# A change to a kernel

A Trainium2 kernel in raw Bass. Each change is traced through the code before it is run; then its result is given, and at the end why.

## The inputs

The reference program's inputs, by name, type and shape:

~~~text
x: float32 [32, 128, 128]
cond_1024: float32 [32, 128]
L0_cond_W: float32 [128, 256]
L0_cond_b: float32 [128]
L0_cond_alpha: float32 [128]
L0_attn_Wq: float32 [128, 128]
L0_attn_bq: float32 [128]
L0_attn_Wk: float32 [128, 128]
L0_attn_bk: float32 [128]
L0_attn_Wv: float32 [128, 128]
L0_attn_bv: float32 [128]
L0_attn_Wo: float32 [128, 128]
L0_attn_bo: float32 [128]
L0_attn_rel_k_emb: float32 [257, 8]
L0_attn_rel_v_emb: float32 [257, 8]
L0_cond2_Wx: float32 [128, 128]
L0_cond2_Wh: float32 [128, 128]
L0_cond2_b: float32 [128]
L0_ffn_router_w: float32 [8, 128]
L0_ffn_expert_w1: float32 [8, 512, 128]
L0_ffn_expert_b1: float32 [8, 512]
L0_ffn_expert_w2: float32 [8, 128, 512]
L0_ffn_expert_b2: float32 [8, 128]
~~~

## The kernel

This version passes the check below. Parts that the changes do not touch are left out, as marked.

~~~python
from contextlib import ExitStack
import concourse.bass as bass
from concourse import mybir
F32 = mybir.dt.float32
U32 = mybir.dt.uint32
I32 = mybir.dt.int32
ALU = mybir.AluOpType
ACT = mybir.ActivationFunctionType
AX = mybir.AxisListType
P = 128
B = 32
T = 128
D = 128
H = 16
DH = D // H
QUAD = 4
NHG = H // QUAD
BANK = 512
E = 8
FF = 512
FC = FF // P
TC = BANK // B
NCH = T // TC
JT = BANK // P
GB = 4
NG = B // GB
N = B * T
NT = N // P
CAP = N + P
NS = 71
NULL = NS - 2 * N // P
MT = NT + 1
REL = 2 * T - 1
LOWEST = -3.0e38
def build(nc, a):
    with ExitStack() as ctx:
        def sb(name, shape, dt=F32):
            return ctx.enter_context(nc.sbuf_tensor(name, shape, dt))
        def sem(name):
            return ctx.enter_context(nc.semaphore(name))
        s2_dram = nc.dram_tensor("s2_scratch", (H * B, T, T), F32).ap()
# ... lines 42 to 54 left out
        OT = q_all[:].rearrange("p b t -> p (b t)").rearrange("p (t b) -> p t b", b=B)
        xT = k_all[:].rearrange("p b t -> p (b t)").rearrange("p (t b) -> p t b", b=B)
        TOT = hs[:].rearrange("p t b -> p (t b)").rearrange("p (b h d) -> p b h d", h=H, d=DH)
        att = ctx.enter_context(ExitStack())
        def sba(name, shape, dt=F32):
            return att.enter_context(nc.sbuf_tensor(name, shape, dt))
        KB = [sba(f"KB{i}", [P, QUAD, QUAD, T]) for i in range(2)]
        HH = H // 2
        RING = 4
# ... lines 64 to 67 left out
        def sbs(name, shape, dt=F32):
            return scan.enter_context(nc.sbuf_tensor(name, shape, dt))
# ... lines 70 to 75 left out
        RK = sbs("RK", [P, REL])
        QD = [sbs(f"QD{i}", [P, QUAD, QUAD, B]) for i in range(3)]
        SETS = 4
        stage = [sbs(f"s2stage{i}", [P, NHG, QUAD, T]) for i in range(SETS)]
        banks = ctx.enter_context(nc.psum_tensor("banks", [P, 8 * BANK], F32))
        ps = [banks[:, i * BANK:(i + 1) * BANK] for i in range(8)]
# ... lines 82 to 109 left out
        VG = B // 4
        parts = ((0, 1), (1, 3), (3, 4))
        PARTS = len(parts)
        NQ = T // QUAD
        LATE = 9
        def state(t):
            return hs[:, t, :] if t >= 0 else h0[:]
        def relk_window(j, t):
            return RK[32 * j:32 * j + 32, T - 1 - t:2 * T - 1 - t]
        def load_keys(sp, g):
            for h in range(QUAD):
                sp.dma_start(KB[g % 2][h::QUAD, h], k_all[h::QUAD, 4 * g:4 * g + 4, :]).then_inc(s_kb[g % 2], 16)
        s2_in = s2_dram.rearrange("(h p r) q k -> q h p r k", h=H, r=2)
        def load_relative(sp, U):
            b, half = U // 2, U % 2
            src = s2_in[:, b % H:b % H + 1, half * HH:(half + 1) * HH, b // H:b // H + 1, :]
            sp.dma_start(s2t[U % RING][:], src.rearrange("q a p r k -> q (a p r) k")).then_inc(s_s2l[U % RING], 16)
        def values(pe, g, bank):
            for j in range(4):
                mm = pe.matmul(ps[bank][:, j * D:(j + 1) * D], hs[:, :, 4 * g + j], wv[:], start=True, stop=True)
            mm.then_inc(s_vps, 1)
        def copy_values(dve, g, bank):
            dve.wait_ge(s_vps, g + 1)
            dve.tensor_tensor(V9[:, 4 * g:4 * g + 4, :, 0:DH], ps[bank][:].rearrange("p (b h d) -> p b h d", b=4, d=DH),
                              bv_bc[:].rearrange("p (h d) -> p h d", d=DH).unsqueeze(1).broadcast_to([P, 4, H, DH]),
                              ALU.add).then_inc(s_vf, 1)
        def quad(G):
            return slice(QUAD * G, QUAD * G + QUAD)
        with nc.Block() as block:
# ... lines 139 to 171 left out
            def _(pe):
                pe.wait_ge(s_scan_in, 16 * 4)
                def column_products(bank, lo, hi, w, moving, first, last):
                    for c in range(QUAD):
                        at = slice(32 * c, 32 * c + 32)
                        mm = pe.matmul(ps[bank][at, lo:hi], w[:, at], moving, start=first, stop=last,
                                       tile_position=(0, 32 * c), skip_group_check=True)
                    return mm
                def project(w, bank, G):
                    return column_products(bank, 0, QUAD * B, w, hs[:, quad(G), :], True, True)
                def input_sums(G):
                    if G == 0 or G == QUAD:
                        pe.wait_ge(s_x[G // QUAD], 16)
                    column_products(G % 2, 0, QUAD * B, wz, xT1[:, quad(G), :], True, False)
                def query_sums(G):
                    if G == 0:
                        pe.wait_ge(s_att_in, 16 * 4)
                    else:
                        pe.wait_ge(s_qf, G)
                    project(wq, 2, G).then_inc(s_qps, 1)
                def key_sums(G):
                    if G:
                        pe.wait_ge(s_kf, G)
                    project(wk, 3, G).then_inc(s_kps, 1)
# ... lines 196 to 211 left out
                for t in range(T):
                    SG, k = t // QUAD, t % QUAD
                    G = SG - 2
# ... lines 215 to 250 left out
                def copy_keys(G):
                    act.wait_ge(s_kps, G + 1)
                    act.activation(k_all[:, :, quad(G)].rearrange("p b t -> p t b"),
                                   ps[3][:, 0:QUAD * B].rearrange("p (t b) -> p t b", b=B), ACT.Identity,
                                   bias=cols[:, 3:4]).then_inc(s_kf, 1)
# ... lines 256 to 267 left out
                def copy_last(G):
                    act.wait_ge(s_s2, G + 1)
                    act.wait_ge(s_s2w[G % SETS], 16 * (G // SETS))
                    for j in (2, 3):
                        op = act.activation(stage[G % SETS][:, j].rearrange("p q k -> p (q k)"), ps[4 + j][:], ACT.Copy)
                    op.then_inc(s_s2e, 1)
# ... lines 274 to 283 left out
            def _(dve):
                dve.wait_ge(s_scan_in, 16 * 4)
                dve.tensor_scalar(leak[:], cols[:, 1:2], -1.0, 1.0, ALU.mult, ALU.add).then_inc(s_leak, 1)
                def copy_queries(G):
                    sums = ps[2][:, 0:QUAD * B].rearrange("p (t b) -> p t b", b=B)
                    dve.wait_ge(s_qps, G + 1)
                    dve.tensor_scalar(q_all[:, :, quad(G)].rearrange("p b t -> p t b"), sums, cols[:, 2:3], None,
                                      ALU.add).then_inc(s_qf, 1)
                def copy_scores(G, x):
                    if x == 0:
                        dve.wait_ge(s_s2, G + 1)
                        if G >= SETS:
                            dve.wait_ge(s_s2w[G % SETS], 16 * (G // SETS))
                    lo, hi = parts[x]
                    dve.tensor_copy(stage[G % SETS][:, lo:hi].rearrange("p g q k -> p (g q k)"),
                                    banks[:, (4 + lo) * BANK:(4 + hi) * BANK]).then_inc(s_s2c, 1)
                for t in range(T):
                    SG, k = t // QUAD, t % QUAD
                    G = SG - 2
# ... lines 303 to 333 left out
                dve.tensor_copy(wf[:], ps[2][:, 0:D])
                dve.tensor_tensor(bias2[:], ps[2][:, D:D + 1], cols[:, 5:6], ALU.add).then_inc(s_wfc, 1)
            @block.gpsimd
            def _(pool):
# ... lines 338 to 341 left out
                def block_queries(G):
                    pool.wait_ge(s_qf, G + 1)
                    if G >= 3:
                        pool.wait_ge(s_s2, G - 2)
                    for h in range(QUAD if G < NQ - 1 else 2):
                        t = QUAD * (G + 1) + 1 + h // 2
                        if h % 2 == 0 and t < T:
                            pool.wait_ge(s_pre, t + 1)
                        op = pool.tensor_scalar(QD[G % 3][:, :, h, :], q_all[:, :, quad(G)].rearrange("p b t -> p t b"),
                                                mask[:, h:h + 1], None, ALU.mult)
                    op.then_inc(s_qd, 1)
# ... lines 353 to 355 left out
        def column_products(pe, bank, lo, hi, w, moving, first=True, last=True):
            for c in range(QUAD):
                at = slice(32 * c, 32 * c + 32)
                mm = pe.matmul(ps[bank][at, lo:hi], w[:, at], moving, start=first, stop=last,
                               tile_position=(0, 32 * c), skip_group_check=True)
            return mm
        def inputs_of_scan2(pe, m, w, columns, lo, n, first):
            return column_products(pe, m % 2, lo * B, (lo + n) * B, w,
                                   columns[:, m * TC + lo:m * TC + lo + n, :], first and lo == 0, False)
        with ExitStack() as st4:
            def sb4(name, shape, dt=F32):
                return st4.enter_context(nc.sbuf_tensor(name, shape, dt))
            UG = 2 * GB
            NU = NG * UG
            LEAD = 3
            PAIRS = B // 2
            QL = 32
            QJ = T // QL
            JOBS = 4
            JOB_AT = (1, 2, 3, 4)
            PIECE_AT = (5, 6, 8, 9)
            LAST_PIECE_AT = (5, 6, 7, 7)
            QPJ = QL // JOBS
            GBH = GB * H
            PT = [sb4(f"PT{i}", [P, GBH // 2, T // 2 + 1, 2, 2]) for i in range(2)]
# ... lines 381 to 411 left out
            def relative_jobs(S, odd):
                g, s = S // UG, S % UG
                return 0 if g < 1 else 2 * (min(g, NG) - 1) + (sum(x % 2 == odd and x < s for x in JOB_AT) if g < NG else 0)
            def bank6_jobs(S):
                return max(0, (S - 1) // 2) + relative_jobs(S, 1)
            def w1_copied(b):
                return bank6_jobs(2 * b + 2) + 1
            def pieces_before(S):
                return sum(UG * (g + 1) + x < S for g in range(NG - 1)
                           for x in (PIECE_AT if g < NG - 2 else LAST_PIECE_AT))
            with nc.Block() as block:
                @block.sync
                def _(sp):
                    for U in range(RING // 2, NU):
                        if U >= RING:
                            sp.wait_ge(s_add, U - RING + 1)
                        load_relative(sp, U)
                        if U % UG == UG // 2 and 0 < U // UG < NG - 1:
                            sp.wait_ge(s_s1, UG * (U // UG))
                            load_keys(sp, U // UG + 1)
                    for i in range(2):
                        sp.wait_ge(s_kb[i], NG // 2 * 16 * QUAD)
                    sp.dma_start(xT[:], a["xT"]).then_inc(s_xb, 16)
                    sp.wait_ge(s_xb, 16)
                @block.gpsimd
                def _(pool):
                    def shift(U):
                        pool.wait_ge(s_add, U + 1)
                        pool.tensor_tensor(sc[U % RING][:], sc[U % RING][:],
                                           mx[U % RING][:].unsqueeze(2).broadcast_to([P, HH, T]), ALU.subtract)\
                            .then_inc(s_sub, 1)
                    def add_value(b):
                        if b == 0:
                            pool.wait_ge(s_tot, 2)
                        pool.wait_ge(s_wn, b + 1)
                        pool.wait_ge(s_acc2, pieces_before(2 * b + 4))
                        pool.tensor_tensor(TOT[:, b], TOT[:, b], wn[b % 2][:], ALU.add).then_inc(s_acc1, 1)
                    def add_relative(n, values):
                        to = TOT[:, n % 2 * H:(n % 2 + 1) * H, n // 2, :]
                        turned = w2q[n % 2][:, :, 0:DH]
                        pool.wait_ge(s_w2t, n + 1)
                        pool.wait_ge(s_rec, n + 1)
                        pool.tensor_tensor(turned, turned, rec[:, n * H:(n + 1) * H].unsqueeze(2)
                                           .broadcast_to([P, H, DH]), ALU.mult).then_inc(s_w2n, 1)
                        pool.wait_ge(s_w2n, n + 1)
                        pool.wait_ge(s_acc1, values)
                        pool.tensor_tensor(to, to, w2q[n % 2][:, :, 0:DH], ALU.add).then_inc(s_acc2, 1)
                    def clear(i):
                        at = slice(i * B // 2, (i + 1) * B // 2)
                        pool.memset(TOT[:, at], 0.0).then_inc(s_tot, 1)
# ... lines 462 to 477 left out
                def _(pe):
                    def content_scores(b):
                        g = b // GB
                        if b % GB == 0:
                            pe.wait_ge(s_kb[g % 2], (g // 2 + 1) * (16 * QUAD))
                        if b:
                            pe.wait_ge(s_add, 2 * b)
                        for j in range(QUAD):
                            mm = pe.matmul(ps[j][:], q_all[32 * j:32 * j + 32, b, :],
                                           KB[g % 2][32 * j:32 * j + 32, :, b % GB, :], start=True, stop=True,
                                           tile_position=(32 * j, 0))
                            if j % 2:
                                mm.then_inc(s_s1, 1)
                    def turn_scores(U):
                        pe.wait_ge(s_sub, U + 1)
                        for x in range(2):
                            if U:
                                pe.wait_ge(s_exp, 2 * U - 1 + x)
                            blocked = ps[4 + x][:].rearrange("p (a q h x) -> p a h q x", a=2, h=2, x=2)
                            for j in range(4):
                                mm = pe.transpose(blocked[:, j // 2, j % 2], sc[U % RING][:, 4 * x + j, :], ident[:])
                            mm.then_inc(s_tr, 1)
                    def value_product(b):
                        S = 2 * b + 2
# ... lines 502 to 515 left out
                    def relative_product(g, k, bank):
                        for ql in range(k * QPJ, (k + 1) * QPJ):
                            for j in range(QJ):
                                q = QL * j + ql
                                mm = pe.matmul(ps[bank][32 * j:32 * j + DH, ql % QPJ * GBH:(ql % QPJ + 1) * GBH],
                                               relv[:, T - 1 - q, :], PT[g % 2][:, :, q // 2, :, q % 2],
                                               start=True, stop=True, tile_position=(0, 32 * j))
                        mm.then_inc(s_w2, 1)
                    def turn_values(b):
                        pe.wait_ge(s_e6, w1_copied(b))
                        if b == 0:
                            pe.wait_ge(s_vf, VG)
                        else:
                            pe.wait_ge(s_wn, b)
                            pe.wait_ge(s_e7, relative_jobs(2 * b + 3, 0))
                        for i in range(4):
                            mm = pe.transpose(ps[7][:, i * T:(i + 1) * T], w1e[:, i * T:(i + 1) * T], ident[:])
                        mm.then_inc(s_w1t, 1)
# ... lines 534 to 578 left out
                    def scores(U):
                        r = U % RING
                        dve.wait_ge(s_s1, U + 1)
                        dve.wait_ge(s_s2l[r], (U // RING + 1) * 16)
                        if U >= RING:
                            dve.wait_ge(s_tr, (U - RING + 1) * 2)
                        for h in range(HH):
                            op = dve.tensor_tensor_reduce(out=sc[r][:, h, :],
                                                          in0=ps[2 * (U % 2) + h // 4][:, h % 4 * T:(h % 4 + 1) * T],
                                                          in1=s2t[r][:, h, :], scale=1.0, scalar=LOWEST, op0=ALU.add,
                                                          op1=ALU.max, accum_out=mx[r][:, h:h + 1])
                        op.then_inc(s_add, 1)
                    def normalise_values(b):
                        turned = ps[7][:].rearrange("p (h r) -> p h r", r=32)
                        at = rec[:, b * H:(b + 1) * H].unsqueeze(2)
                        dve.wait_ge(s_w1t, b + 1)
                        dve.reciprocal(at, turned[:, :, DH:DH + 1]).then_inc(s_rec, 1)
                        dve.wait_ge(s_rec, b + 1)
                        if b >= 2:
                            dve.wait_ge(s_acc1, b - 1)
                        dve.tensor_tensor(wn[b % 2][:], turned[:, :, 0:DH], at.broadcast_to([P, H, DH]), ALU.mult)\
                            .then_inc(s_wn, 1)
                    def turn_relative(n):
                        if n >= 2:
                            dve.wait_ge(s_acc2, n - 1)
                        dve.transpose(w2q[n % 2][:].rearrange("p h r -> p (h r)"),
                                      w2e[:, n % GB * H:(n % GB + 1) * H, :].rearrange("p h q -> p (h q)"))\
                            .then_inc(s_w2t, 1)
# ... lines 607 to 632 left out
                    def numerators(U):
                        g, u = U // UG, U % UG
                        pairs = PT[g % 2][:, :, 0:T // 2].rearrange("p a q h x -> p a (q h x)")
                        if u == 0 and g >= 2:
                            act.wait_ge(s_w2, JOBS * (g - 1))
                        for x in range(2):
                            act.wait_ge(s_tr, 2 * U + x + 1)
                            act.activation(pairs[:, 2 * (2 * u + x):2 * (2 * u + x) + 2],
                                           ps[4 + x][:].rearrange("p (a r) -> p a r", a=2), ACT.Exp,
                                           scale=DH ** -0.5).then_inc(s_exp, 1)
                    def copy_relative(g, k, bank, done):
                        act.wait_ge(s_w2, JOBS * g + k + 1)
                        if k == 0 and g >= 1:
                            act.wait_ge(s_w2t, GB * g)
                        act.activation(w2e[:, :, k * QPJ:(k + 1) * QPJ],
                                       ps[bank][:].rearrange("p (q n) -> p n q", n=GBH), ACT.Copy).then_inc(done, 1)
# ... lines 649 to 667 left out
        SEG = NCH * E
        x1r = sb("x1r", [P, NT, D])
        xg_dram = nc.dram_tensor("expert_inputs", (E * CAP + NULL * P, D + 1), F32).ap()
        yg_dram = nc.dram_tensor("expert_outputs", (2 * N + (E + NULL) * P, D), F32).ap()
        h2 = [sb(f"h2_{i}", [P, TC, B]) for i in range(2)]
        w1a = sb("w1a", [P, E, FF + FC])
        w2all = sb("w2all", [P, E, FC * D + D])
        widths = {"rwT": E, "upper": P, "iota": E, "ebase": E, "marks": E * MT, "hops": 2 * SEG, "turns": 2,
                  "padid": E + NULL, "destf": 2 * JT, "bo": D}
# ... lines 677 to 689 left out
        cut = sb("cut", [P, E])
# ... lines 691 to 698 left out
        rows = [sb(f"rows{i}", [P, 2 * JT, D + 1]) for i in range(2)]
        slotu = [sb(f"slotu{i}", [P, 2 * JT], U32) for i in range(2)]
        top = sb("top", [P, JT, 8])
        topi = sb("topi", [P, JT, 8], U32)
        topf = sb("topf", [P, JT, 8])
        lg = sb("lg", [P, JT, E])
# ... lines 705 to 731 left out
        s_slot = sem("rows_and_slots_ready")
        s_sc = [sem(f"rows_scattered{i}") for i in range(2)]
        s_slotf = sem("slot_numbers_ready")
        s_init = sem("routing_start_values_set")
        s_tab = sem("tile_table_ready")
        s_end = sem("expert_ends_ready")
        s_val = sem("tile_values_ready")
        s_row = sem("tile_values_in_rows")
        s_fill = sem("padding_scattered")
        WEIGHTS_IN = 2 * 16 * E
        VLINKS = 20
        RX = 8
        CA = 5
        NA = 4 * RX
        NB = NS - NA
        ALINKS = 7
        TLINKS = 16
        SPREAD = 2 * RX
        assert NA <= (2 * CA * BANK - E * (P - 1)) // P and NB >= 2 * N // P + E - 1 - NA
        def tiles_until(c):
            return 2 * (max(c, CA - 1) + 1) * BANK // P + E - 1
        def before(m, j):
            return h2[m % 2][:, j - 1, :] if j else h2[1 - m % 2][:, TC - 1, :] if m else hc[:]
        def chunks(step):
            for m in range(NCH + 1):
                step(m, m < NCH, m >= 1)
        xr = [sb(f"xr{i}", [P, D + 1]) for i in range(RX)]
        yr = [sb(f"yr{i}", [P, D]) for i in range(RX)]
        xt = [sb(f"xt{i}", [P, P]) for i in range(2)]
        w1b = [sb(f"w1b{i}", [P, FF + FC]) for i in range(2)]
        w2b = [sb(f"w2b{i}", [P, FC * D + D]) for i in range(2)]
        hid = [sb(f"hid{i}", [P, FC, P]) for i in range(2)]
        s_xr = [sem(f"tile_rows_loaded{i}") for i in range(RX)]
        s_ys = [sem(f"tile_outputs_scattered{i}") for i in range(RX)]
        s_tx = sem("tile_transposed")
        s_xt = sem("tile_columns_ready")
        s_w1 = sem("first_weights_ready")
        s_up = sem("hidden_sums_ready")
        s_hid = sem("hidden_ready")
        s_dn = sem("output_sums_ready")
        s_yr = sem("tile_outputs_ready")
        s_w2r = sem("second_weights_ready")
        s_tpass = sem("gpsimd_tile_wait_passed")
        UNROLLED = SPREAD + 2 * RX
        def over_tiles(eng, step, late=None):
            for i in range(UNROLLED // RX):
                if late and i == UNROLLED // RX - 1:
                    late()
                for k in range(RX):
                    step(i, k, i * RX + k, True, True)
            with eng.Fori(UNROLLED // RX, NS // RX) as i:
                for k in range(RX):
                    step(i, k, i * RX + k, True, True)
            for k in range(RX - 1):
                i = NS // RX
                step(i, k, i * RX + k, k < RX - 2, k < RX - 3)
        RY = 4
        yb = [sb(f"yb{i}", [P, 2, JT, D]) for i in range(RY)]
        s_yb = [sem(f"expert_outputs_loaded{i}") for i in range(RY)]
        s_o0 = sem("first_choice_added")
        s_sum = sem("chunk_summed")
        s_out = sem("output_written")
        COMBINE = 50
        def loaded_behind(c):
            return max(tiles_until(c) - 1 + RX, COMBINE + 2 + 2 * c)
        def stored_behind(c):
            return COMBINE + JT * (c + 1) + RX - 2
        assert all(COMBINE + JT * c >= loaded_behind(c) - RX + 4 for c in range(NCH - 1))
        def fill(eng, e):
            end = eng.value_load(ends[0:1, e:e + 1], min_val=0, max_val=E * CAP - P)
            eng.dma_start(xg_dram[bass.ds(end, P), :], pad[:, e, :]).then_inc(s_fill, 16)
        pause = sb("pause", [P, P])
        s_pause = sem("gpsimd_paused")
        def scatter_step(c, k):
            return (c + 1) * TC + 11 + 2 * k
        behind_scan = [(NCH - 2, k) for k in range(2 * JT) if scatter_step(NCH - 2, k) >= T]
        left_over = behind_scan + [(NCH - 1, k) for k in range(2 * JT)]
        scatter_tiles = dict(zip((1, 2, 4, 5, 7, 9, 11, 13, 15, 17, 19, 21, 23), left_over, strict=True))
        assert scatter_tiles[9] == (NCH - 1, 0) and scatter_step(NCH - 3, 2 * JT - 1) < T
        with nc.Block() as block:
            @block.sync
            def _(sp):
                sp.dma_start(packed[:], a["packed"]).then_inc(s_rin, 16)
                sp.dma_start(x1r[:], a["xrow"]).then_inc(s_xrow, 16)
                sp.wait_ge(s_pad, 1)
                sp.dma_start(xg_dram[E * CAP:, :].rearrange("(n p) w -> p n w", p=P), pad[:, E:, :]).then_inc(s_null, 16)
                sp.wait_ge(s_null, 16)
                for e in range(E):
                    sp.wait_ge(s_h2, (e // 2 + 1) * TC + 1)
                    sp.dma_start(w1a[:, e], a["w1b1"][:, e]).then_inc(s_win, 16)
                    sp.dma_start(w2all[:, e], a["w2b2"][:, e]).then_inc(s_win, 16)
                sp.wait_ge(s_win, WEIGHTS_IN)
                sp.wait_ge(s_tab, ALINKS)
                for o in range(2):
                    sp.wait_ge(s_sc[o], (CA + 1 - o) // 2 * 16 * 2 * JT)
                def load(t):
                    i, k = t // RX, t % RX
                    first = sp.value_load(tab[0:1, 1, t:t + 1], min_val=0, max_val=E * CAP + (NULL - 1) * P)
                    if i:
                        sp.wait_ge(s_ys[k], i * 16)
                    sp.dma_start(xr[k][:], xg_dram[bass.ds(first, P), :]).then_inc(s_xr[k], 16)
                yin = yg_dram[0:2 * N, :].rearrange("(x c p j) d -> c x p j d", x=2, j=JT, p=P)
                rows_out = a["out"].rearrange("(c p j) d -> c p j d", j=JT, p=P)
                def load_outputs(c):
                    if c >= RY:
                        sp.wait_ge(s_sum, c - RY + 1)
                    for x in range(2):
                        sp.dma_start(yb[c % RY][:, x], yin[c, x]).then_inc(s_yb[c % RY], 16)
                def store(c, sums, lo=0, hi=JT):
                    sp.wait_ge(s_sum, sums)
                    sp.dma_start(rows_out[c][:, lo:hi], x1r[:, c * JT + lo:c * JT + hi, :]).then_inc(s_out, 16)
                for t in range(NS):
                    if t == NA:
                        sp.wait_ge(s_fill, 16 * E)
                        for o in range(2):
                            sp.wait_ge(s_sc[o], NCH // 2 * 16 * 2 * JT)
                        sp.wait_ge(s_tab, TLINKS)
                    load(t)
                    if t == SPREAD:
                        sp.wait_ge(s_end, 1)
                    if SPREAD <= t < SPREAD + E:
                        fill(sp, t - SPREAD)
                    for c in range(NCH - 1):
                        if t == loaded_behind(c):
                            load_outputs(c)
                        if t == stored_behind(c):
                            store(c, c + 1)
                for c in range(NCH - 1):
                    if stored_behind(c) >= NS and COMBINE + JT * (c + 1) < NS:
                        store(c, c + 1)
                for k in range(RX):
                    sp.wait_ge(s_ys[k], 16 * (NS // RX + (k < NS % RX)))
                load_outputs(NCH - 1)
                for c in range(NCH - 1):
                    if COMBINE + JT * (c + 1) >= NS:
                        store(c, c + 1)
                store(NCH - 1, NCH, 0, JT // 2)
                store(NCH - 1, NCH + 1, JT // 2, JT)
                sp.wait_ge(s_out, 16 * (NCH + 1))
            @block.tensor
            def _(pe):
                def step(m, scan_on, route_on):
                    r, o = m % 2, 1 - m % 2
                    if not scan_on:
                        pe.wait_ge(s_h2, T + 1)
                    if m == 1:
                        pe.wait_ge(s_init, 1)
                    for j in range(TC):
                        if scan_on:
                            t = m * TC + j
                            pe.wait_ge(s_h2, t + 1)
                            column_products(pe, r, j * B, (j + 1) * B, wh2, before(m, j), False, True).then_inc(s_r, 1)
                            if 6 <= j < 10 and m + 1 < NCH:
                                inputs_of_scan2(pe, m + 1, wx2, xT, 4 * (j - 6), 4, True)
                            if 11 <= j < 15 and m + 1 < NCH:
                                inputs_of_scan2(pe, m + 1, wf, OT, 4 * (j - 11), 4, False)
                            if j in (0, 1, 10, 15):
                                k = (0, 1, 10, 15).index(j)
                                if k == 0 and m >= 2:
                                    pe.wait_ge(s_x1r, m - 1)
                                outputs = OT[:, m * TC + 4 * k:m * TC + 4 * k + 4, :].rearrange("p t b -> p (t b)")
                                mm = column_products(pe, 6 - m % 2, k * P, (k + 1) * P, outputs, wo[:])
                                if k == JT - 1:
                                    mm.then_inc(s_y, 1)
                        if scan_on and j in (5, 9, 13):
                            if j == 5 and m == 0:
                                pe.wait_ge(s_rin, 16)
                            if j == 5 and 1 <= m < NCH - 1:
                                pe.wait_ge(s_ea, m)
                            if j == 5 and m == NCH - 1:
                                pe.wait_ge(s_tab, ALINKS)
                            logits(m, (j - 5) // JT)
                        if not route_on:
                            continue
                        c = m - 1
                        at_rt = 3 if scan_on else 6
                        def rows_of(k):
                            mm = column_products(pe, at_rt, k * P, (k + 1) * P, states(o, k), ident[:])
                            if k == JT - 1:
                                mm.then_inc(s_rt, 1)
                        if j == 1:
                            logits(c, JT - 1)
                        if j == 2:
                            pe.wait_ge(s_slot, c + 1)
                        if 2 <= j < 2 + JT:
                            if scan_on:
                                rows_of(j - 2)
                            elif j == 2:
                                for k in range(JT):
                                    rows_of(k)
                        if j == 7 and scan_on:
                            positions(c, 4, 0)
                        if j == 15 and scan_on and c == CA:
                            table_rows(0)
                def states(r, k):
                    return h2[r][:].rearrange("p t b -> p (t b)")[:, k * P:(k + 1) * P]
                def logits(c, k):
                    mm = column_products(pe, 2 if c < NCH - 1 else 7, k * E, (k + 1) * E, states(c % 2, k), rwT[:])
                    if k == JT - 1:
                        mm.then_inc(s_lg, 1)
                def positions(c, bank, lo):
                    pe.wait_ge(s_sel, c + 1)
                    chosen = both[:].rearrange("p j e -> p (j e)")
                    column_products(pe, bank, lo, lo + JT * E, upper, chosen)
                    column_products(pe, bank, lo + JT * E, lo + 2 * JT * E, ones, chosen).then_inc(s_pos, 1)
                def table_rows(n):
                    pe.wait_ge(s_val, n + 1)
                    pe.matmul(ps[7][0:32, P:3 * P], ones[:, 0:32], spread[:].rearrange("p v s -> p (v s)"), start=True,
                              stop=True, tile_position=(0, 0), skip_group_check=True).then_inc(s_row, 1)
# ... lines 941 to 943 left out
                def turn(i, k, s):
                    pe.wait_ge(s_xr[k % RX], i * 16 + 16)
                    pe.wait_ge(s_xt, s + 1)
                    pe.transpose(ps[k % 2][:, 0:P], xr[k % RX][:, 0:D], ident[:]).then_inc(s_tx, 1)
                def up(k, s):
                    pe.wait_ge(s_xt, s + 3)
                    pe.wait_ge(s_w1, s + 1)
                    pe.wait_ge(s_hid, s + 1)
                    for f in range(FC):
                        mm = pe.matmul(ps[2 + k % 2][:, f * P:(f + 1) * P], w1b[k % 2][:, f * P:(f + 1) * P], xt[k % 2][:],
                                       start=True, stop=True)
                    mm.then_inc(s_up, 1)
# ... lines 956 to 958 left out
                def step(i, k, s, has_next, has_second):
                    if has_second:
                        turn(i + (k + 2) // RX, k + 2, s + 2)
                    if has_next:
                        up(k + 1, s + 1)
                    if isinstance(s, int) and s == 4:
                        positions(NCH - 1, 7, JT * E)
                    if isinstance(s, int) and s == 12:
                        table_rows(1)
                    pe.wait_ge(s_hid, s + 3)
                    pe.wait_ge(s_w2r, s + 1)
                    pe.wait_ge(s_yr, s + 1)
                    for f in range(FC):
                        mm = pe.matmul(ps[4 + k % 2][:, 0:D], hid[k % 2][:, f, :], w2b[k % 2][:, f * D:(f + 1) * D],
                                       start=(f == 0), stop=(f == FC - 1))
                    mm.then_inc(s_dn, 1)
                over_tiles(pe, step)
            @block.scalar
            def _(act):
                act.sem_inc(s_h2, 1)
                def step(m, scan_on, route_on):
                    r = m % 2
                    for j in range(TC):
                        if scan_on:
                            t = m * TC + j
                            act.wait_ge(s_r, t + 1)
                            act.activation(h2[r][:, j, :], ps[r][:, j * B:(j + 1) * B], ACT.Tanh,
                                           bias=bias2[:]).then_inc(s_h2, 1)
                        if route_on and scan_on and j == 5:
                            act.wait_ge(s_ea, m)
                            act.activation(ex[:], lg[:], ACT.Exp).then_inc(s_eb, 1)
# ... lines 990 to 994 left out
                def gelu(k, s):
                    act.wait_ge(s_up, s + 3)
                    act.wait_ge(s_dn, s + 1)
                    for f in range(FC):
                        op = act.activation(hid[k % 2][:, f, :], ps[2 + k % 2][:, f * P:(f + 1) * P], ACT.Gelu,
                                            bias=w1b[k % 2][:, FF + f:FF + f + 1])
                    op.then_inc(s_hid, 1)
                def weights(k, s):
                    e = act.value_load(tab[0:1, 0, bass.ds(s, 1)], min_val=0, max_val=E - 1)
                    act.wait_ge(s_hid, s + 1)
                    act.wait_ge(s_up, s + 1)
                    act.activation(w1b[k % 2][:].unsqueeze(1), w1a[:, bass.ds(e, 1), :], ACT.Copy).then_inc(s_w1, 1)
                weights(0, 0)
                weights(1, 1)
                gelu(0, 0)
                def step(i, k, s, has_next, has_second):
                    if has_second:
                        weights(k, s + 2)
                    if has_next:
                        gelu(k + 1, s + 1)
                def late():
                    act.wait_ge(s_tab, TLINKS)
# ... lines 1017 to 1021 left out
            def _(pool):
                pool.wait_ge(s_rin, 16)
                pool.memset(ones[:], 1.0)
                pool.memset(pad[:, :, 0:D], 0.0)
                pool.tensor_copy(pad[:, :, D].bitcast(U32), padid[:]).then_inc(s_pad, 1)
                def step(m, scan_on, route_on):
                    if not route_on:
                        return
                    if not scan_on:
                        return
                    c = m - 1
                    pool.wait_ge(s_slot, c + 2)
                    for k in range(2 * JT):
                        if scatter_step(c, k) < T:
                            pool.wait_ge(s_h2, scatter_step(c, k) + 1)
                            scatter(c, k)
                def scatter(c, k):
                    o = c % 2
                    pool.indirect_dma_start(xg_dram, bass.IndirectOffsetOnAxis(slotu[o][:, k:k + 1], 0),
                                            rows[o][:, k, :], None).then_inc(s_sc[o], 16)
                chunks(step)
                rests = [0]
                def rest():
                    rests[0] += 1
                    pool.memset(pause[:], 0.0).then_inc(s_pause, 1)
                    pool.wait_ge(s_pause, rests[0])
                def step(i, k, s, has_next, has_second):
                    pool.wait_ge(s_yr, s + 3)
                    pool.sem_inc(s_tpass, 1)
                    pool.indirect_dma_start(yg_dram, bass.IndirectOffsetOnAxis(xr[k][:, D:].bitcast(U32), 0),
                                            yr[k][:], None).then_inc(s_ys[k], 16)
                    if isinstance(s, int) and s in scatter_tiles:
                        c, n = scatter_tiles[s]
                        if (c, n) == (NCH - 1, 0):
                            pool.wait_ge(s_slot, NCH + 1)
                        rest()
                        scatter(c, n)
                        rest()
                over_tiles(pool, step)
            @block.vector
            def _(dve):
                dve.sem_inc(s_slot, 1)
                dve.wait_ge(s_rin, 16)
                dve.wait_ge(s_pad, 1)
                for i, at in enumerate((E, SEG)):
                    dve.memset(jumps[i][:, :, at:], 0.0)
                dve.tensor_copy(offs[:, 0, :], ebase[:]).then_inc(s_init, 1)
                dve.wait_ge(s_init, 1)
                def add_rows(m):
                    at = x1r[:, m * JT:(m + 1) * JT, :]
                    dve.tensor_tensor(at, at, bo_bc[:].unsqueeze(1).broadcast_to([P, JT, D]), ALU.add).then_inc(s_bo, 1)
                    dve.wait_ge(s_y, m + 1)
                    dve.wait_ge(s_bo, m + 1)
                    dve.tensor_tensor(at, ps[6 - m % 2][:].rearrange("p (j d) -> p j d", d=D), at, ALU.add).then_inc(s_x1r, 1)
                n = [0]
                def tlink(op):
                    n[0] += 1
                    op.then_inc(s_tab, 1)
                    dve.wait_ge(s_tab, n[0])
                def count(out, lo, op, link):
                    link(dve.tensor_tensor(gt[:, :, lo:], offs[:, 0, :].unsqueeze(2).broadcast_to([P, E, MT - lo]),
                                           marks[:, :, lo:], op))
                    link(dve.tensor_reduce(out, gt[:, :, lo:], AX.X, ALU.add))
                def tile_values(i):
                    tlink(dve.tensor_reduce(value[:], jumps[i][:], AX.X, ALU.add))
                    dve.tensor_tensor(spread[:], ident[:].unsqueeze(1).broadcast_to([P, 2, P]),
                                      value[:].unsqueeze(2).broadcast_to([P, 2, P]), ALU.mult).then_inc(s_val, 1)
                def tile_table(i, lo, hi):
                    dve.wait_ge(s_row, i + 1)
                    tlink(dve.tensor_copy(tab[0:32, :, lo:hi],
                                          ps[7][0:32, P:3 * P].rearrange("p (v s) -> p v s", v=2)[:, :, 0:hi - lo]))
                def early_table(part):
# ... lines 1094 to 1097 left out
                    if part == 1:
                        dve.tensor_scalar(leaps[:], full[:], float(-P), float(CAP), ALU.mult, ALU.add)
                        tlink(dve.tensor_tensor_scan(filled[:], ones[:, 0:E], full[:], 0.0, ALU.mult, ALU.add))
                        dve.tensor_scalar(cut[:], filled[:], float(NA), None, ALU.min)
                        dve.scalar_tensor_tensor(out=jumps[0][:, 0, 0:E], in0=filled[:], scalar=turns[:, 0:1],
                                                 in1=ones[:, 0:E], op0=ALU.is_le, op1=ALU.mult)
# ... lines 1104 to 1106 left out
                        tlink(dve.tensor_tensor(begun[:, 0, 1:E], cut[:, 1:E], cut[:, 0:E - 1], ALU.subtract))
                        dve.tensor_scalar(jumps[1][:, 1, SEG + 1:], begun[:, 0, 0:1], float(P), None, ALU.mult)
                        tile_values(0)
                    if part == 2:
                        tile_table(0, 0, NA)
                        assert n[0] == ALINKS, n
                def late_table(part):
# ... lines 1114 to 1117 left out
                    if part == 1:
# ... lines 1119 to 1121 left out
                        dve.tensor_tensor(shift[:, 0:SEG - 1], each[:, 1:SEG], each[:, E:SEG + E - 1], ALU.subtract)
                        dve.tensor_scalar(shift[:, SEG - 1:], each[:, SEG + E - 1:], -1.0, None, ALU.mult)
                    if part == 2:
                        tlink(dve.tensor_tensor_scan(passed[:], ones[:, 0:SEG], fresh[:], 0.0, ALU.mult, ALU.add))
                        tlink(dve.scalar_tensor_tensor(out=shift[:], in0=shift[:], scalar=float(P), in1=hops[:, 1, :],
                                                       op0=ALU.mult, op1=ALU.add))
                        dve.scalar_tensor_tensor(out=jumps[1][:, 0, 0:SEG], in0=passed[:], scalar=turns[:, 0:1],
                                                 in1=hops[:, 0, :], op0=ALU.is_le, op1=ALU.mult)
# ... lines 1130 to 1137 left out
                def link(c, op):
                    k[0] += 1
                    op.then_inc(s_v, 1)
                    dve.wait_ge(s_v, c * VLINKS + k[0])
                def over_e(v):
                    return v.unsqueeze(len(v.shape)).broadcast_to([*v.shape, E])
                def choose(c, bank, part):
# ... lines 1145 to 1157 left out
                    if part == 2:
# ... lines 1159 to 1161 left out
                        link(c, op)
                        dve.tensor_tensor(both[:], sel[:, 0], sel[:, 1], ALU.add).then_inc(s_sel, 1)
                def state_rows(c, bank, part):
                    to = rows[c % 2]
                    if part == 0:
                        dve.wait_ge(s_rt, c + 1)
                        if c >= 2:
                            dve.wait_ge(s_sc[c % 2], c // 2 * 16 * 2 * JT)
                    dve.tensor_copy(to[:, part * JT:(part + 1) * JT, 0:D], ps[bank][:].rearrange("p (j d) -> p j d", d=D))
                    if part == 1:
                        link(c, dve.tensor_copy(to[:, :, D].bitcast(U32), destf[:]))
                        link(c, dve.tensor_scalar(destf[:], destf[:], float(BANK), None, ALU.add))
                def slots(c, bank, lo, part):
                    if part == 0:
                        dve.wait_ge(s_pos, c + 1)
                        totals = ps[bank][:, lo + JT * E:lo + 2 * JT * E].rearrange("p (j e) -> p j e", e=E)
                        for j in range(JT):
                            link(c, dve.tensor_tensor(offs[:, j + 1, :], offs[:, j, :], totals[:, j, :], ALU.add))
                    if part == 1:
                        link(c, dve.tensor_tensor(pos[:], ps[bank][:, lo:lo + JT * E].rearrange("p (j e) -> p j e", e=E),
                                                  offs[:, 0:JT, :], ALU.add))
                        dve.tensor_copy(offs[:, 0, :], offs[:, JT, :])
                        link(c, dve.tensor_tensor(exs[:], sel[:], pos[:].unsqueeze(1).broadcast_to([P, 2, JT, E]), ALU.mult))
                    if part == 2:
                        dve.tensor_reduce(slotf[:], exs[:], AX.X, ALU.add).then_inc(s_slotf, 1)
                        dve.wait_ge(s_slotf, c + 1)
                        dve.tensor_copy(slotu[c % 2][:], slotf[:].rearrange("p x j -> p (x j)")).then_inc(s_slot, 1)
                def weights(c):
                    dve.wait_ge(s_eb, c + 1)
                    dve.tensor_reduce(small[:, 0, :], ex[:], AX.X, ALU.add)
                    link(c, dve.tensor_tensor(exs[:], sel[:], ex[:].unsqueeze(1).broadcast_to([P, 2, JT, E]), ALU.mult))
                    link(c, dve.tensor_reduce(er[:], exs[:], AX.X, ALU.add))
                    link(c, dve.tensor_tensor(small[:, 1, :], er[:, 0], er[:, 1], ALU.add))
                    link(c, dve.scalar_tensor_tensor(out=small[:, 2, :], in0=small[:, 0, :], scalar=1e-9,
                                                     in1=small[:, 1, :], op0=ALU.mult, op1=ALU.add))
                    link(c, dve.reciprocal(small[:, 3, :], small[:, 2, :]))
                    op = dve.tensor_tensor(wts[:, :, c * JT:(c + 1) * JT], er[:],
                                           small[:, 3, :].unsqueeze(1).broadcast_to([P, 2, JT]), ALU.mult)
                    if c == NCH - 1:
                        link(c, op)
                def step(m, scan_on, route_on):
                    if not route_on:
                        return
                    if not scan_on:
                        return
                    c = m - 1
                    k[0] = 0
                    for part in range(3):
                        choose(c, 2, part)
                    for part in range(2):
                        state_rows(c, 3, part)
                    for part in range(3):
                        slots(c, 4, 0, part)
                    if c == CA:
                        early_table(1)
                    weights(c)
                    count(begun[:, c + 1, :], 0, ALU.is_gt, lambda op: link(c, op))
                    assert k[0] == VLINKS, k
                    if c == CA - 1:
                        early_table(0)
                    if c == CA:
                        early_table(2)
                    if m == 1:
                        dve.wait_ge(s_xrow, 16)
                        add_rows(0)
                    add_rows(m)
                    dve.wait_ge(s_slot, c + 2)
# ... lines 1229 to 1244 left out
                dve.sem_inc(s_xt, 2)
                dve.sem_inc(s_yr, 2)
                def columns(k, s):
                    dve.wait_ge(s_tx, s + 1)
                    dve.wait_ge(s_up, s + 1)
                    dve.tensor_copy(xt[k % 2][:], ps[k % 2][:, 0:P]).then_inc(s_xt, 1)
                def tile_weights(k, s):
                    e = dve.value_load(tab[0:1, 0, s:s + 1], min_val=0, max_val=E - 1)
                    dve.wait_ge(s_dn, s + 1)
                    dve.wait_ge(s_yr, s + 1)
                    dve.tensor_scalar(w2b[k % 2][:].unsqueeze(1), w2all[:, bass.ds(e, 1), :], 1.0, None, ALU.mult)\
                        .then_inc(s_w2r, 1)
                columns(0, 0)
                columns(1, 1)
                tile_weights(0, 0)
                def add_choices(c, part, last):
                    held = yb[c % RY]
                    for x in range(2):
                        for j in part:
                            n = c * JT + j
                            op = dve.scalar_tensor_tensor(out=x1r[:, n, :], in0=held[:, x, j, :],
                                                          scalar=wts[:, x, n:n + 1], in1=x1r[:, n, :],
                                                          op0=ALU.mult, op1=ALU.add)
                        if x == 0:
                            firsts[0] += 1
                            op.then_inc(s_o0, 1)
                            dve.wait_ge(s_o0, firsts[0])
                    if last:
                        op.then_inc(s_sum, 1)
                firsts = [0]
                def combine(s):
                    c, j = (s - COMBINE) // JT, (s - COMBINE) % JT
                    if j == 0:
                        dve.wait_ge(s_yb[c % RY], c // RY * 32 + 32)
                    add_choices(c, (j,), j == JT - 1)
                for s in range(NS):
                    turn, slot = s // RX, s % RX
                    if s + 2 < NS:
                        columns(s + 2, s + 2)
                    if s + 1 < NS:
                        tile_weights(s + 1, s + 1)
                    if s < SPREAD:
                        route_last(s)
                    if s >= COMBINE:
                        combine(s)
                    dve.wait_ge(s_dn, s + 3)
                    if turn:
                        dve.wait_ge(s_ys[slot], turn * 16)
                    dve.wait_ge(s_w2r, s + 1)
                    dve.tensor_tensor(yr[slot][:], ps[4 + s % 2][:, 0:D], w2b[s % 2][:, FC * D:], ALU.add).then_inc(s_yr, 1)
                for s in range(NS, COMBINE + JT * (NCH - 1)):
                    combine(s)
                weights(NCH - 1)
                c = NCH - 1
                dve.wait_ge(s_yb[c % RY], c // RY * 32 + 32)
                add_choices(c, (0, 1), True)
                add_choices(c, (2, 3), True)
def kernel(x, cond_1024, L0_cond_W, L0_cond_b, L0_cond_alpha, L0_attn_Wq, L0_attn_bq, L0_attn_Wk, L0_attn_bk,
           L0_attn_Wv, L0_attn_bv, L0_attn_Wo, L0_attn_bo, L0_attn_rel_k_emb, L0_attn_rel_v_emb,
           L0_cond2_Wx, L0_cond2_Wh, L0_cond2_b, L0_ffn_router_w, L0_ffn_expert_w1, L0_ffn_expert_b1,
           L0_ffn_expert_w2, L0_ffn_expert_b2):
    import numpy as np
    import concourse.bacc as bacc
    from concourse.bass_utils import run_bass_kernel_spmd
    f = np.asarray
    dh = np.arange(P).reshape(QUAD, QUAD, DH).transpose(0, 2, 1).ravel()
    xt = f(x).transpose(2, 1, 0)
    def rows(v):
        return np.tile(np.asarray(v, np.float32)[None, :], (P, 1))
    last_e, not_end = np.arange(NCH * E) % E == E - 1, np.arange(NCH * E) < NCH * E - 1
    arrays = {
        "xT": xt,
        "xrow": f(x).transpose(1, 0, 2).reshape(NT, P, D).transpose(1, 0, 2),
        "wod": f(L0_attn_Wo),
        "xz": np.stack([np.zeros_like(xt), xt], axis=-1),
        "condT": f(cond_1024).T,
        "wh": f(L0_cond_W)[:, :D].T, "wz": f(L0_cond_W)[:, D:].T,
# ... lines 1322 to 1327 left out
        "mask": np.tile(np.eye(QUAD, dtype=np.float32), (P // QUAD, 1)),
        "relv": f(L0_attn_rel_v_emb)[REL:0:-1],
        "ident": np.eye(P, dtype=np.float32),
        "w1b1": np.concatenate([f(L0_ffn_expert_w1).transpose(2, 0, 1),
                                f(L0_ffn_expert_b1).reshape(E, FC, P).transpose(2, 0, 1)], axis=2),
        "w2b2": np.concatenate([f(L0_ffn_expert_w2).reshape(E, D, FC, P).transpose(3, 0, 2, 1).reshape(P, E, FC * D),
                                rows(f(L0_ffn_expert_b2).ravel()).reshape(P, E, D)], axis=2),
        "packed": np.concatenate([
            f(L0_ffn_router_w).T, np.triu(np.ones((P, P), np.float32), 1), rows(np.arange(E)), rows(np.arange(E) * CAP),
            rows((np.arange(E)[:, None] * CAP + np.arange(MT)[None, :] * P).ravel()),
            rows(np.concatenate([np.where(last_e, 1 - E, 1) * not_end, np.where(last_e & (not_end > 0), 1 - E, 1) * CAP])),
            np.arange(P)[:, None] * np.array([[1, P]]),
            2 * N + np.arange(E + NULL)[None, :] * P + np.arange(P)[:, None],
            (np.arange(2)[None, :, None] * N + np.arange(JT)[None, None, :]
             + np.arange(P)[:, None, None] * JT).reshape(P, 2 * JT),
            rows(f(L0_attn_bo))], axis=1).astype(np.float32),
    }
    arrays = {n: np.ascontiguousarray(v) for n, v in arrays.items()}
    nc = bacc.Bacc("TRN2", target_bir_lowering=False, num_devices=1)
    a = {n: nc.dram_tensor(f"in_{n}", v.shape, mybir.dt.from_np(v.dtype), kind="ExternalInput").ap()
         for n, v in arrays.items()}
    a["out"] = nc.dram_tensor("out_rows", (T * B, D), F32, kind="ExternalOutput").ap()
# ... lines 1350 to 1354 left out
~~~

## The check

Each version is built for the chip and then run in the instruction-level simulator with its race detector on. The run must end, and the outputs must be finite and agree with the reference within bounds. A version can fail by a data race, a semaphore race, a deadlock, NaN or inf, wrong values, a read of memory that it has not written, or a refusal by the build. The simulator fills memory that was never written with NaN and refuses most reads of bytes that still belong to an earlier tile.

## Change 1, to the kernel above

~~~diff
--- before.py
+++ after.py
@@ -756,7 +756,7 @@
             for m in range(NCH + 1):
                 step(m, m < NCH, m >= 1)
         xr = [sb(f"xr{i}", [P, D + 1]) for i in range(RX)]
-        yr = [sb(f"yr{i}", [P, D]) for i in range(RX)]
+        yr = [sb(f"yr{i}", [P, D + 1]) for i in range(RX)]
         xt = [sb(f"xt{i}", [P, P]) for i in range(2)]
         w1b = [sb(f"w1b{i}", [P, FF + FC]) for i in range(2)]
         w2b = [sb(f"w2b{i}", [P, FC * D + D]) for i in range(2)]
@@ -828,7 +828,7 @@
                     i, k = t // RX, t % RX
                     first = sp.value_load(tab[0:1, 1, t:t + 1], min_val=0, max_val=E * CAP + (NULL - 1) * P)
                     if i:
-                        sp.wait_ge(s_ys[k], i * 16)
+                        sp.wait_ge(s_yr, t - RX + 3)
                     sp.dma_start(xr[k][:], xg_dram[bass.ds(first, P), :]).then_inc(s_xr[k], 16)
                 yin = yg_dram[0:2 * N, :].rearrange("(x c p j) d -> c x p j d", x=2, j=JT, p=P)
                 rows_out = a["out"].rearrange("(c p j) d -> c p j d", j=JT, p=P)
@@ -1048,8 +1048,8 @@
                 def step(i, k, s, has_next, has_second):
                     pool.wait_ge(s_yr, s + 3)
                     pool.sem_inc(s_tpass, 1)
-                    pool.indirect_dma_start(yg_dram, bass.IndirectOffsetOnAxis(xr[k][:, D:].bitcast(U32), 0),
-                                            yr[k][:], None).then_inc(s_ys[k], 16)
+                    pool.indirect_dma_start(yg_dram, bass.IndirectOffsetOnAxis(yr[k][:, D:].bitcast(U32), 0),
+                                            yr[k][:, 0:D], None).then_inc(s_ys[k], 16)
                     if isinstance(s, int) and s in scatter_tiles:
                         c, n = scatter_tiles[s]
                         if (c, n) == (NCH - 1, 0):
@@ -1290,8 +1290,9 @@
                     dve.wait_ge(s_dn, s + 3)
                     if turn:
                         dve.wait_ge(s_ys[slot], turn * 16)
+                    dve.tensor_copy(yr[slot][:, D:].bitcast(U32), xr[slot][:, D:].bitcast(U32))
                     dve.wait_ge(s_w2r, s + 1)
-                    dve.tensor_tensor(yr[slot][:], ps[4 + s % 2][:, 0:D], w2b[s % 2][:, FC * D:], ALU.add).then_inc(s_yr, 1)
+                    dve.tensor_tensor(yr[slot][:, 0:D], ps[4 + s % 2][:, 0:D], w2b[s % 2][:, FC * D:], ALU.add).then_inc(s_yr, 1)
                 for s in range(NS, COMBINE + JT * (NCH - 1)):
                     combine(s)
                 weights(NCH - 1)
~~~

### Trace

1. Hunks in order.
- `yr[i]` grows from D to D+1 columns: 4 bytes per partition times 8 slots.
- `load(t)` drops `sp.wait_ge(s_ys[k], i * 16)` for `sp.wait_ge(s_yr, t - RX + 3)`.
- The gpsimd scatter takes its row indices from `yr[k][:, D:]`, data from `yr[k][:, 0:D]`.
- The vector engine gains a `tensor_copy` of column D from `xr[slot]` to `yr[slot]`, and its sum now writes `yr[slot][:, 0:D]`.

2. Space: the data grow by 32 bytes per partition, and the full total cannot be formed from the printed lines. Shapes agree: [P, 1] to [P, 1], and [P, D] for sum and scatter source.

3. Does the copy keep the index bits? Both sides are bitcast to U32. The Trainium skill says VectorE computes in fp32, exact for integers only below 2^24. The largest index is below 2N + (E + NULL)·P = 8192 + 15·128 = 10112, so it survives.

4. Is the index present before the copy reads it? For s=0, PE `turn` waits `s_xr[k]` at 16, transposes and increments `s_tx`; `columns(0, 0)` waits `s_tx` >= 1. For s=30 (slot 6, turn 3), `s_xr[6]` >= 64 precedes the transpose and `columns(30, 30)` waits `s_tx` >= 31. The copy at step s comes after that wait. For s=70, `columns` is issued at step 68. Closed.

5. Can the copy overwrite an index still used by a scatter? At s=8, `dve.wait_ge(s_ys[slot], turn * 16)` requires 16 on slot 0, which is tile 0's scatter. The copy stands below that wait. At s=0 nobody used the slot. The sum after it writes disjoint columns, so there is no hazard between these neighbours.

6. Does `s_yr` publish both writes? `dve.sem_inc(s_yr, 2)` plus one per step gives s+3 after the sum of step s. The vector queue is strict FIFO, and the sum follows the copy; the pipeline is drained between ordinary operations. Pool waits `s_yr` >= s+3 before the scatter, so bytes 0:D and D are written by then.

7. May `load(t)` refill `xr[k]`? t=8 waits `s_yr` >= 3, meaning step 0 ended; t=40 waits 35, step 32; t=70 waits 65, step 62. By that point PE's transpose of tile t-8 is done (through `s_tx`) and the vector copy was the last reader of column D. The gpsimd queue no longer reads `xr`. The refill itself is ordered.

8. Deadlock? Load 8 needs step 0, which needs only loads and compute of early tiles. Step 8 needs scatter 0, which needs `s_yr` >= 3. No cycle appears. The final waits on `s_ys` stay 9·16 for slots 0 to 6 and 8·16 for slot 7, matching 71 tiles.

9. What else did the removed wait order? The sync queue also runs `load_outputs(c)`, which reads `yin[c, x]` from `yg_dram`, the tensor scattered into. In that function the only wait is `sp.wait_ge(s_sum, c - RY + 1)` for c >= 4. The position is `loaded_behind(c)`, `max(tiles_until(c) - 1 + RX, COMBINE + 2 + 2 * c)`. The RX term relies on load t having waited for scatter t-8.

10. Numbers: for c=6, `tiles_until(6)` = 2·7·4+7 = 63, so t = max(70, 64) = 70. Previously, loads 63 to 70 waited for scatters 55 to 62. Now the wait is `s_yr` >= 65, step 62's sum. That step waited `s_ys` only for tile 54. So completed scatters are known only through tile 54.

11. Does another wait restore it? `s_sum` >= 3 for c=6 comes from `combine(61)`, after step 60, which proves scatters through 52. `store(2, 3)` at t=68 waits the same value. `s_tpass` is incremented before the scatter is issued and cannot prove its completion. Scatter completion is shown here by the full `s_ys` count; the Trainium skill says DMAs are unordered without their completion semaphore.

12. Do tiles past 54 touch the rows being read? Chunks 0 to 6 hold 7·512·2 = 7168 assignments, at least 56 tiles of 128 rows. Tiles 0 to 54 hold at most 7040, so a tile numbered 55 or more writes rows of some chunk <= 6. Every such chunk is loaded at t <= 70, with scatters proved only through at most 54. This holds whatever the left-out table lines choose. The last chunk, c=7, still follows the final `s_ys` waits.

13. The `xr` and `yr` handoffs close. The unordered pair is the gpsimd scatter into `yg_dram` against the sync queue's read in `load_outputs`, missing on every schedule. Stale values are only a possible consequence. The forecast is a data race in DRAM.

Verdict before the run: it fails with a data race (chance of passing: 6 in 100).

### Result

The version failed with a data race.

~~~text
RaceCondition: Single-core race (core 0)
READ(expert_outputs) without proper synchronization with prior op WRITE(expert_outputs) that updates tile_outputs_scattered1 to 112, but this READ only waited on tile_outputs_scattered1 >= 96. Both are SDMA packets (numbered per (queue, engine) ring, over the whole run, in the order their producers registered them): prior is packet #113 on SWDGE queue 0 (qPoolDynamic) engine 0; current is packets on HWDGE queue of SP (qSPDynamicHW) engines 0,1,2,3,4,5,6,7,8,9,10,11,12,13,14,15 (#249 on engine 0): different DMA queues, and nothing but a waited semaphore orders packets across queues. Remedy: wai [cut]
Prior Instruction I-13683 :  PL DMACopy out=[dt.float32@expert_outputs_set:[[128, 10112], [1, 128]]] in=[dt.float32@yr1_set:[[129, 128], [1, 128]], dt.uint32@yr1_set+128:[[129, 128], [1, 1]], R[Pool_last_index_13681]] queue=qPoolDynamic mode=Copy oob_is_err=True cce_op=AluOpType.bypass single_packet=False ant_dge_precooked=False  update:S[tile_outputs_scattered1]+=16
Current Instruction I-9379 :  SP DMACopy wait:S[chunk_summed]>=2 out=[dt.float32@yb1_set:[[1024, 128], [1, 512]]] in=[dt.float32@expert_outputs_set+327680:[[512, 128], [1, 512]]] queue=qSPDynamicHW mode=Copy oob_is_err=True cce_op=AluOpType.bypass single_packet=False ant_dge_precooked=True  update:S[expert_outputs_loaded1]+=16
~~~

## Trying a fix

Step 9 found this fault. The message shows it at c = 5, t = 62: the read, offset 327680, waits `chunk_summed` >= 2, while the prior scatter is tile 49, count 112 on slot 1. The known 96 covers only tile 41.

~~~diff
--- before.py
+++ after.py
@@ -854,4 +854,6 @@
                     for c in range(NCH - 1):
                         if t == loaded_behind(c):
+                            for k in range(RX):
+                                sp.wait_ge(s_ys[k], 16 * ((t - k) // RX))
                             load_outputs(c)
                         if t == stored_behind(c):
~~~

Each early `load_outputs` now waits for all scatters through tile t - 8: at t = 62 slot 1 needs 112 and slot 7 needs 96. The `xr` refill keeps its `s_yr` wait. Later `s_ys` increments follow the vector wait on the same slot's earlier scatter, so the counts are safe. The awaited scatters precede the combine that needs the load, so no cycle appears. The remaining risk is a hidden second race. Chance of passing: 92 in 100.

The patched version passed the check.

The run confirms the forecast: with the waits before `load_outputs(c)`, the check passes; no chip ran this version. It is a cure, because each early load follows the scatters through tile t - 8, as before the change. It takes back part of the change: at the seven early chunk loads, t = 54 to 70, the in-order sync queue waits for `s_ys` again. Other refills keep the `s_yr` wait.

## Why change 1 failed

The deciding rule is that of step 11: across queues, as the message puts it, nothing but a waited semaphore orders one DMA's write before another DMA's read. Before the change, the refill wait `sp.wait_ge(s_ys[k], i * 16)` protected the read by its place earlier on the same queue: loads through 62 proved every scatter through tile 54. A chip could load stale expert outputs; not run.

The trace in hindsight. The forecast was right. Steps 9 to 12 decided it. They worked the case at chunk 6, t = 70, with scatters proved through tile 54; the run reported the same gap at chunk 5, where they are proved through tile 48. The counts 63, 70, 7168 and 7040 hold on recounting.

Step 6 is false in "the pipeline is drained between ordinary operations": the Trainium skill's VectorE page says that a next op that is not held starts earlier, and that the DRAIN is no data-visibility fence. Step 7 leans on the same point for the copy's read. The patched version keeps the copy without its own increment, so the checker accepts it; a chip did not run it. The pass also settles the space and deadlock doubts for the check. Step 4's case s=0 rests on a `turn` call for tile 0 that is not among the printed lines; steps 9 to 12 rest on no left-out line.

To carry over. When a semaphore wait before a buffer refill is replaced by a narrower one, list every later access on that queue, such as a read of the DRAM tensor that the awaited DMAs write, and recount which completions each is still proved to follow.
